# Mixture-of-experts feed-forward, rotary multi-head attention, then the feed-forward again

A Trainium2 kernel in raw Bass, and a series of changes to it. Each change is traced through the code, then its result is given.

The kernel runs `ffn(0)`, an attention over 8 batches of 256 rows with 16 heads, and `ffn(1)`, with one instruction stream per engine. In the feed-forward, rows are scattered to 23 slot tiles of sorted tokens and pass through their experts, while a shared expert runs over four chunks. The attention is a software pipeline of turns from -2 to 8. TensorE scores run ahead, VectorE reduces row maxima, the maxima are split into three bf16 columns of `parts`, and transposed scores go through ScalarE's `Exp` before `values` accumulates in `pvbank`. Buffers are mostly double by batch parity, the three `stbank` banks rotate, and counting semaphores such as `s_filled`, `m_split`, `st_filled` and `pv_done` order all engines.

## The inputs

The reference program's inputs, by name, type and shape:

~~~text
L0_attn_x: float32 [8, 256, 128]
L0_attn_W_q: float32 [128, 128]
L0_attn_W_k: float32 [128, 128]
L0_attn_W_v: float32 [128, 128]
L0_attn_W_o: float32 [128, 128]
L0_ffn_gate_w: float32 [8, 128]
L0_ffn_shared_gate: float32 [256, 128]
L0_ffn_shared_up: float32 [256, 128]
L0_ffn_shared_down: float32 [128, 256]
L0_ffn_r_gate: float32 [8, 256, 128]
L0_ffn_r_up: float32 [8, 256, 128]
L0_ffn_r_down: float32 [8, 128, 256]
~~~

## The kernel

This version passes the check below. Parts that the changes do not touch are left out, as marked.

~~~python
from contextlib import ExitStack
import concourse.bass as bass
from concourse import mybir
from concourse.alu_op_type import AluOpType as ALU
import numpy as np
ACT = mybir.ActivationFunctionType
AX = mybir.AxisListType
F32 = mybir.dt.float32
BF16 = mybir.dt.bfloat16
I32 = mybir.dt.int32
U32 = mybir.dt.uint32
P = 128
D = 128
B, L = 8, 256
H, DH = 16, 8
F = 256
E = 8
N = B * L
TILES = N // P
CHUNK = 4
CHUNKS = TILES // CHUNK
SLOT_TILES = TILES + E - 1
FIRST = (4, 12)
STEP = [(slice(0, f), slice(f, TILES)) for f in FIRST]
BEFORE_RSTD = 3
HELD = 4
SURE = FIRST[1] - (E - 1)
LOADS = [(0, 2), (2, SURE), (SURE, 8), (8, 12), (12, 16), (16, 20), (20, SLOT_TILES)]
HOME = [f + E - 1 for f in FIRST]
PIECES = [(0, 2), (2, 4), (4, 8), (8, 12), (12, 14), (14, TILES)]
LOAD_OF = [k for k, (j0, j1) in enumerate(LOADS) for j in range(j0, j1)]
ROW = D + 1
EPS = 1e-5
KROWS = 64
MCOL = 6 * DH
QUADS = H // 4
def build(nc, x_in, wqkv_in, wo_in, wgate_in, shgu_in, shdn_in, rgu_in, rdn_in, tab_in, tabb_in, out):
    ctx = ExitStack()
    with ctx:
        def sb(name, shape, dt):
            return ctx.enter_context(nc.sbuf_tensor(name, shape, dt))
        def sem(name):
            return ctx.enter_context(nc.semaphore(name))
        def sems(name, n):
            return [sem(f"{name}{i}") for i in range(n)]
# ... lines 46 to 111 left out
        xs_dram = nc.dram_tensor("xs_sorted", (SLOT_TILES * P, ROW), F32, kind="Internal").ap()
        xs_slots = xs_dram.rearrange("(j p) d -> p j d", p=P)
        y_dram = nc.dram_tensor("y_by_token", (N + SLOT_TILES * P, D), F32, kind="Internal").ap()
# ... lines 115 to 134 left out
        bank = [ctx.enter_context(nc.psum_tensor(f"bank{i}", [P, 512], F32)) for i in range(8)]
# ... lines 136 to 140 left out
        def logits_of(n, b):
            s = STEP[n][b]
            return logits_bank[n][b][:, 0:(s.stop - s.start) * E]
        def turned_bank(n, c):
            return bank[2 * n + c % 2]
# ... lines 146 to 167 left out
        a_stats, a_rstd, a_xn = sem("a_stats"), sem("a_rstd"), sem("a_xn")
        roped, rotated, part1, rem_ready, part2, part3, vx_ready = (sem(n) for n in ("roped", "rotated", "part1", "rem_ready", "part2", "part3", "vx_ready"))
        s_filled, s_reduced, m_split = sem("s_filled"), sem("s_reduced"), sem("m_split")
        qk_turned = [sems(f"qk_turned{half}", 2) for half in range(2)]
        st_filled, exp_done, pv_done, pv_copied = sem("st_filled"), sem("exp_done"), sem("pv_done"), sem("pv_copied")
        o_ready = sem("o_ready")
        first_turned, first_by_act, first_by_dve = (sem(n) for n in ("first_turned", "first_by_act", "first_by_dve"))
        class Steps:
            def __init__(self, eng, s):
                self.eng, self.s, self.n = eng, s, 0
            def note(self, ins):
                ins.then_inc(self.s, 1)
                self.n += 1
            def link(self, ins):
                ins.then_inc(self.s, 1)
                self.n += 1
                self.eng.wait_ge(self.s, self.n)
        HH = H // 2
        AHEAD = 5
        def part_at(u, t, q, rows):
            return parts[u][:, t, :, q, :, rows]
        def by_half(a_):
            return a_.rearrange("p (f h d) -> p f h d", f=2, d=DH)
        class Turn:
            def __init__(self, i):
                self.i, self.u, self.v = i, i % 2, 1 - i % 2
                has = lambda k: 0 <= i + k < B
                self.e, self.m, self.pr, self.nx, self.nx2, self.f = (has(k) for k in (0, 1, 2, 3, 4, -1))
            def unit(self, n):
                k = n + H - HH + AHEAD
                b, half, k = (self.i + k // H, k % H // HH, k % HH)
                return (b, half, k) if 0 <= b < B else None
            def early(self, late):
                c = self.i - late - (B - CHUNKS)
                return c if 0 <= c < CHUNKS - 1 else None
        def first_turns(t, q):
            rows = qkT[0][:, 0, q, :, t * P:(t + 1) * P]
            return rows, stbank[t + t * q][:].bitcast(BF16)[:, q * 512:(q + 1) * 512].rearrange("p (r s) -> p r s", r=4)
        def work_of(name):
            return work[uses.index(name) % 2]
        def st_bank(i, h):
            return (H * i + h) % 3
        def attention(turn):
            for i in range(-2, B + 1):
                turn(Turn(i))
        def routed(turn):
            for j in range(-1, SLOT_TILES + 1):
                turn(j, j % 2, lambda d, j=j: 0 <= j + d < SLOT_TILES)
        block = ctx.enter_context(nc.Block())
        @block.sync
        def _(sp):
            def turn_rows(b, half, t):
                u, s = b % 2, slice(t * P, (t + 1) * P)
                sp.wait_ge(part3, 2 * b + t + 1)
                if b >= 2:
                    sp.wait_ge(st_filled, H * (b - 2) + HH * (half + 1))
                sp.dma_start_transpose(
                    qkT[u][:, half, :, :, s].rearrange("p q r s -> p (q r) s"),
                    parts[u][:, t, half].rearrange("p q h c -> p (q h c)")).then_inc(qk_turned[half][u], 16)
            def attention_rows(batches):
                for b in batches:
                    for half in range(int(b == 0), 2):
                        for t in range(2):
                            turn_rows(b, half, t)
            xv = x_in.rearrange("p (c i d) -> c p i d", i=CHUNK, d=D)
            sp.dma_start(x[:, 0:CHUNK, :], xv[0]).then_inc(x_loaded[0], 16)
            sp.dma_start(tab[:], tab_in).then_inc(tab_loaded, 16)
            sp.dma_start(tabb[:], tabb_in).then_inc(tab_loaded, 16)
            sp.dma_start(wgate[:], wgate_in).then_inc(gate_loaded, 16)
            for c in range(1, CHUNKS):
# ... lines 238 to 246 left out
            for n in range(2):
# ... lines 248 to 258 left out
                for k, (i0, i1) in enumerate(PIECES):
# ... lines 260 to 263 left out
                    if i0 == FIRST[n]:
                        sp.wait_ge(y_scattered[1], 16 * sum(SLOT_TILES - h for h in HOME[:n + 1]))
                    sp.dma_start(yg[:, i0:i1, :], yv[:, i0:i1, :]).then_inc(y_loaded[k], 16)
                if n == 0:
# ... lines 268 to 274 left out
        def _(pool):
# ... lines 276 to 278 left out
            g.memset(zero[:], 0.0).then_inc(consts_set, 1)
            pool.wait_ge(consts_set, 2)
            def ffn_rstd(n, c):
                pool.wait_ge(ln_stats, n * CHUNKS + c + 1)
                s = slice(c * CHUNK, (c + 1) * CHUNK)
                st.link(g.tensor_scalar_add(rstd[:, s], meanvar[:, s, 1], EPS))
                g.tensor_tensor(rstd[:, s], rstd[:, s], neghalf[:, s], ALU.pow).then_inc(ln_rstd, 1)
            def scatter(n, b, tiles):
                pool.wait_ge(slot_ready, 2 * n + b + 1)
                pool.wait_ge(slots_cleared, 16 * (n + 1))
                first = STEP[n][b].start
                done = sum(STEP[m][b].stop - STEP[m][b].start for m in range(n))
                for i in tiles:
                    pool.wait_ge(xs_ready[b], done + i - first + 1)
                    g.indirect_dma_start(
                        xs_dram, bass.IndirectOffsetOnAxis(ap=slot[:, i:i + 1], axis=0), xs[:, i, :], None,
                        bounds_check=SLOT_TILES * P - 1, oob_is_err=False).then_inc(scattered[b], 16)
            def scatter_results(n):
                for j in range(SLOT_TILES):
# ... lines 298 to 309 left out
            scatter(0, 1, range(FIRST[0], TILES))
            pool.wait_ge(consts_set, 4)
            pool.wait_ge(buffers_cleared, 2)
            for u in range(2):
                v5 = vx[u][:].rearrange("p t (f s g) c -> p (t f) s g c", f=2, s=2)
                for s_ in range(2):
                    g.memset(v5[:, :, s_, :, 16 + s_:17 + s_], 1.0).then_inc(consts_set, 1)
                for t in range(2):
                    g.memset(part_at(u, t, 1, slice(MCOL, MCOL + 3)), 1.0).then_inc(consts_set, 1)
            def turn(T, piece=None):
                i, u, v = T.i, T.u, T.v
                def split_max(b, half):
                    w, h0 = b % 2, half * HH
                    pool.wait_ge(s_reduced, H * b + HH * half + HH)
                    m = negmax[:, w, :, h0:h0 + HH]
                    mc = [parts[w][:, :, half, 0, :, MCOL + k] for k in range(3)]
                    st.link(g.tensor_copy(mc[0], m))
                    st.link(g.tensor_tensor(mrem[:], m, mc[0], ALU.subtract))
                    st.link(g.tensor_copy(mc[1], mrem[:]))
                    g.tensor_tensor(mc[2], mrem[:], mc[1], ALU.subtract).then_inc(m_split, 1)
                def clear_max_parts():
                    pool.wait_ge(filled["mb"], i + 1)
                    for t in range(2):
                        g.memset(part_at(u, t, 0, slice(MCOL, MCOL + 3)), 0.0)
                def rotate(t):
                    pool.wait_ge(roped, 2 * (i + 2) + t + 1)
                    g.tensor_tensor(rot[:, t, :], rc[:, t, :], rs[:, t, :], ALU.add).then_inc(rotated, 1)
                def remainder(t):
                    pool.wait_ge(part1, 2 * (i + 2) + t + 1)
                    for q in range(2):
                        cols = slice(q * D, (q + 1) * D)
                        ins = g.tensor_tensor(by_half(rem[:, t, cols]), by_half(rot[:, t, cols]), part_at(u, t, q, slice(2 * DH, 3 * DH)), ALU.subtract)
                    ins.then_inc(rem_ready, 1)
                def third(t):
                    pool.wait_ge(part2, 2 * (i + 2) + t + 1)
                    for q, at in ((0, 3), (1, 0)):
                        ins = g.tensor_tensor(
                            part_at(u, t, q, slice(at * DH, (at + 1) * DH)), by_half(rem[:, t, q * D:(q + 1) * D]),
                            part_at(u, t, q, slice(5 * DH, 6 * DH)), ALU.subtract)
                    ins.then_inc(part3, 1)
                def values(t):
                    vs = vstage[:, v, t, :].rearrange("p (f s g d) -> p f s g d", f=2, s=2, g=4)
                    vd = vx[v][:, t].rearrange("p (f s g) c -> p f s g c", f=2, s=2)
                    for k in range(2):
                        ins = g.tensor_copy(vd[:, :, k, :, k * DH:(k + 1) * DH], vs[:, :, k])
                    if t == 1:
                        ins.then_inc(vx_ready, 1)
                def inverse_std():
                    pool.wait_ge(a_stats, i + 4)
                    st.link(g.tensor_scalar_add(rstd2[:, v, :], meanvar2[:, v, :, 1], EPS))
                    g.tensor_tensor(rstd2[:, v, :], rstd2[:, v, :], neghalf[:, 0:2], ALU.pow).then_inc(a_rstd, 1)
                def normalise_rows(t):
                    pool.wait_ge(a_rstd, i + 4)
                    g.tensor_scalar(xn2[:, v, t, :], x[:, 2 * (i + 3) + t, :], meanvar2[:, v, t, 0:1], rstd2[:, v, t:t + 1],
                                    ALU.subtract, ALU.mult).then_inc(a_xn, 1)
                def spread_values():
                    pool.wait_ge(emptied["qkv1"], i + 2)
                    if i >= 1:
                        pool.wait_ge(pv_done, 4 * i)
                    values(0)
                    values(1)
                if piece == "deviation":
                    inverse_std()
                    return
                if i == -2:
                    return
                if i == -1:
                    rotate(0)
                    rotate(1)
                    remainder(0)
                    remainder(1)
                    third(0)
                    third(1)
                    spread_values()
                    inverse_std()
                    normalise_rows(0)
                    normalise_rows(1)
                    return
                if T.e:
                    split_max(i, 1)
                if T.pr:
# ... lines 391 to 413 left out
            def beside_routed(j):
                if j == 13:
                    turn(Turn(-3), "deviation")
                if j == 15:
                    turn(Turn(-2), "deviation")
# ... lines 419 to 426 left out
        def _(act):
            a = nc.scalar
            def copy_chunk(n, c):
                act.wait_ge(xT_filled, n * CHUNKS + c + 1)
                a.copy(xnT[:, c * 512:(c + 1) * 512], turned_bank(n, c)[:]).then_inc(xT_copied, 1)
            def tanh(n, b):
                act.wait_ge(top_ready, 2 * n + b + 1)
                a.activation(tanh_half[:, STEP[n][b]], top[:, STEP[n][b]], ACT.Tanh, scale=0.5).then_inc(tanh_ready, 1)
            def scale(n, b, tiles):
                act.wait_ge(score_ready, 2 * n + b + 1)
                for i in tiles:
                    a.activation(xs[:, i, 0:D], xn[:, i, :], ACT.Copy, scale=score[:, i:i + 1]).then_inc(xs_ready[b], 1)
            def silu(n, c):
                act.wait_ge(sg_filled, n * CHUNKS + c + 1)
                if n * CHUNKS + c:
                    act.wait_ge(sh_ready, n * CHUNKS + c)
                for k in range(2):
                    ins = a.activation(sgate[:, k, :], gate_bank[k][:], ACT.Silu)
                    ins.then_inc(ssilu, 1)
            def ffn(n):
# ... lines 447 to 468 left out
                def copy_gT(j):
                    act.wait_ge(gT_filled, r + j + 1)
                    a.copy(xgT[:, j % 2, :], gT_bank[j % 2][:, 0:P]).then_inc(gT_copied, 1)
                def turn(j, u, has):
                    if has(1):
                        act.wait_ge(gu_filled, r + j + 2)
                        if r + j + 1 >= 2:
                            act.wait_ge(rh_ready, r + j)
                        a.activation(rsg[:, 1 - u, :], gu_bank[1 - u][:, 0:F], ACT.Silu).then_inc(rsilu, 1)
                    if has(3):
                        copy_gT(j + 3)
                    if has(0):
                        act.wait_ge(hT_filled, r + j + 1)
                        if r + j >= 2:
                            act.wait_ge(ry_filled, r + j - 1)
                        a.copy(rhT[:, u, :, :].rearrange("p k s -> p (k s)"), hT_bank[:, 0:2 * P]).then_inc(hT_copied, 1)
                    if n == 0 and j >= 21 and j < 23:
                        attention_turn(Turn(-2), j - 21)
                copy_gT(0)
                copy_gT(1)
                routed(turn)
            def attention_turn(T, piece=None):
                i, u, v = T.i, T.u, T.v
                def exponentials(h):
                    act.wait_ge(st_filled, 16 * i + h + 1)
                    if i >= 1 or h >= 8:
                        act.wait_ge(pv_done, 4 * i + (h // 4 - 1))
                    a.activation(probs[:, h % 8, :], stbank[st_bank(i, h)][:], ACT.Exp, scale=float(DH) ** -0.5).then_inc(exp_done, 1)
                def copy_queries(name):
                    w, seq, half = (u, i, 1) if name == "mb" else (v, i + 1, 0)
                    act.wait_ge(filled[name], seq + 1)
                    a.copy(qkT[w][:, half, 0].rearrange("p r s -> p (r s)"), work_of(name)[:].bitcast(BF16)).then_inc(emptied[name], 1)
                def part(t, rows, src, into, ready, done):
                    act.wait_ge(ready, 2 * (i + 2) + t + 1)
                    if ready is rotated and i >= 0:
                        act.wait_ge(filled["mb"], i + 1)
                    for q in range(2):
                        part_of = by_half(src[:, t, q * D:(q + 1) * D])
# ... lines 507 to 509 left out
                def copy_turned():
                    act.wait_ge(filled["xT"], i + 4)
                    a.copy(xnT2[:, v, :], work_of("xT")[:, 0:L]).then_inc(emptied["xT"], 1)
                first = lambda t: part(t, 3, rot, (slice(0, 6, 2), slice(1, 4)), rotated, part1)
                second = lambda t: part(t, 2, rem, (slice(1, 6, 4), slice(4, 6)), rem_ready, part2)
                if piece is not None:
                    first(piece)
                    return
                if i == -2:
                    second(0)
                    second(1)
                    copy_turned()
                    for t in range(2):
                        act.wait_ge(first_turned, t + 1)
                        for q in range(2 - t):
                            to, src = first_turns(t, q)
                            a.copy(to, src).then_inc(first_by_act, 1)
                    return
                for n in range(H):
                    if T.e:
                        exponentials(n)
                    if i == -1 and n == 10:
                        a.activation(table_use[:, 1:2], neghalf[:, 0:1], ACT.Exp)
                    if n == 2 and T.f:
                        act.wait_ge(pv_done, 4 * i)
                        a.copy(pvs[:].rearrange("p f s -> p (f s)"), pvbank[:]).then_inc(pv_copied, 1)
                    if i == B and n == 4:
                        silu(1, 0)
# ... lines 538 to 542 left out
                        second(0)
                    if n == (8 if i == -1 else 9) and T.pr:
                        second(1)
                    if n == 8 and T.f:
                        act.wait_ge(filled["oT"], i)
                        a.copy(oT[:], work_of("oT")[:, 0:L]).then_inc(emptied["oT"], 1)
                    if n == 12 and T.m:
                        copy_queries("ma")
                    if n == 14 and T.nx and i >= 0:
                        copy_turned()
                    if i == B - 1 and n == 11:
                        tanh(1, 0)
                    if i == B and n == 0:
                        a.activation(table_use[:, 2:3], neghalf[:, 0:1], ACT.Silu)
                        scale(1, 0, range(HELD))
            act.wait_ge(consts_set, 2)
            a.activation(table_use[:, 0:1], neghalf[:, 0:1], ACT.Silu)
            for u in range(2):
                a.copy(parts[u][:].bitcast(F32).rearrange("p t f q h c -> p (t f q h c)"), zero[:].to_broadcast([P, 2048])).then_inc(buffers_cleared, 1)
            ffn(0)
            attention(attention_turn)
            ffn(1)
        @block.vector
        def _(dve):
            v_ = nc.vector
            st = Steps(dve, dve_step)
            def normalise(o_, x_, mv, r_):
                return v_.tensor_scalar(o_, x_, mv, r_, ALU.subtract, ALU.mult)
            def moments(n, c):
                if n == 0:
                    dve.wait_ge(x_loaded[c], 16)
                else:
                    dve.wait_ge(emptied["wo"], 2 * c + 2)
                for i in range(c * CHUNK, (c + 1) * CHUNK):
                    ins = v_.bn_stats(stats[:, i, :], x[:, i, :])
                st.link(ins)
                for i in range(c * CHUNK, (c + 1) * CHUNK):
                    ins = v_.bn_aggr(meanvar[:, i, :], stats[:, i, :])
                ins.then_inc(ln_stats, 1)
            def normalise_chunk(n, c):
                dve.wait_ge(ln_rstd, n * CHUNKS + c + 1)
                for i in range(c * CHUNK, (c + 1) * CHUNK):
                    ins = normalise(xn[:, i, :], x[:, i, :], meanvar[:, i, 0:1], rstd[:, i:i + 1])
                    ins.then_inc(xn_ready, 1)
            def copy_chunk(n, c):
                dve.wait_ge(xT_filled, n * CHUNKS + c + 1)
                v_.tensor_copy(xnT[:, c * 512:(c + 1) * 512], turned_bank(n, c)[:]).then_inc(xT_copied, 1)
# ... lines 590 to 603 left out
            def weigh(n, b):
                s = STEP[n][b]
                dve.wait_ge(tanh_ready, 2 * n + b + 1)
                v_.tensor_scalar(score[:, s], tanh_half[:, s], 0.5, 0.5, ALU.mult, ALU.add).then_inc(score_ready, 1)
# ... lines 608 to 656 left out
                def shared_add(c):
                    dve.wait_ge(sy_filled, n * CHUNKS + c + 1)
                    s = slice(c * CHUNK, (c + 1) * CHUNK)
                    xc = x[:, s, :].rearrange("p i d -> p (i d)")
                    v_.scalar_tensor_tensor(out=xc, in0=down_bank[:], scalar=0.5, in1=xc, op0=ALU.mult, op1=ALU.add).then_inc(sy_added, 1)
# ... lines 662 to 693 left out
                def turn(j, u, has):
                    if has(1):
                        dve.wait_ge(rsilu, r + j + 2)
                        if r + j >= 1:
                            dve.wait_ge(hT_filled, r + j)
                        v_.tensor_tensor(rh[:, 1 - u, :], rsg[:, 1 - u, :], gu_bank[1 - u][:, F:2 * F], ALU.mult).then_inc(rh_ready, 1)
                    if has(-1):
                        dve.wait_ge(ry_filled, r + j)
                        v_.tensor_copy(ys[:, j - 1, :], ry_bank[:, 0:D]).then_inc(ys_ready, 1)
                    if n == 0:
                        beside_routed(j)
# ... lines 705 to 708 left out
            def add_experts(n, k):
                i0, i1 = PIECES[k]
                if i0 == 0:
                    dve.wait_ge(sy_added, CHUNKS * (n + 1))
                dve.wait_ge(y_loaded[k], 16 * (n + 1))
                v_.scalar_tensor_tensor(out=x[:, i0:i1, :], in0=yg[:, i0:i1, :], scalar=0.5, in1=x[:, i0:i1, :],
                                        op0=ALU.mult, op1=ALU.add).then_inc(ffn_added, i1 - i0)
            def turn(T, piece=None):
                i, u, v = T.i, T.u, T.v
                def copy_queries(name):
                    w, seq, half = (u, i, 1) if name == "mb" else (v, i + 1, 0)
                    dve.wait_ge(filled[name], seq + 1)
                    v_.tensor_copy(qkT[w][:, half, 0].rearrange("p r s -> p (r s)"), work_of(name)[:].bitcast(BF16)).then_inc(emptied[name], 1)
                def maxima(b, half, k):
                    w, h0 = b % 2, half * HH
                    dve.wait_ge(s_filled, H * b + HH * half + k + 1)
                    v_.tensor_reduce(negmax[:, w, :, h0 + k], sbank[(h0 + k) % 2][:].rearrange("p (t s) -> p t s", t=2),
                                     AX.X, ALU.max, negate=True).then_inc(s_reduced, 1)
                def rope(t):
                    name = f"qkv{t}"
                    dve.wait_ge(filled[name], i + 3)
                    if i >= -1:
                        dve.wait_ge(rotated, 2 * (i + 1) + t + 1)
                    bk = work_of(name)
                    qk = bk[:, 0:2 * D]
                    heads = lambda a_: a_.rearrange("p (h d) -> p h d", d=DH)
                    pairs = lambda a_: a_.rearrange("p (h r two) -> p h r two", r=DH // 2, two=2)
                    sn = sin[:, t, :].rearrange("p (r two) -> p r two", two=2)
                    v_.tensor_tensor(heads(rc[:, t, :]), heads(qk), cos[:, t, :].unsqueeze(1).to_broadcast([P, 2 * H, DH]), ALU.mult)
                    for odd in range(2):
                        ins = v_.tensor_tensor(pairs(rs[:, t, :])[:, :, :, odd], pairs(qk)[:, :, :, 1 - odd],
                                               sn[:, :, odd].unsqueeze(1).to_broadcast([P, 2 * H, DH // 2]), ALU.mult)
                    ins.then_inc(roped, 1)
                    if i >= 0:
                        dve.wait_ge(vx_ready, i + 1)
                    v_.tensor_copy(vstage[:, u, t, :], bk[:, 2 * D:3 * D]).then_inc(emptied[name], 1)
                def tile(t, w=1):
                    return x[:, bass.ds(t, w), :].rearrange("p a d -> p (a d)")
                def moments_of(k, w):
                    dve.wait_ge(ffn_added, 2 * (i + k) + 2)
                    for t in range(2):
                        ins = v_.bn_stats(stats2[:, t, :], tile(2 * (i + k) + t))
                    st.link(ins)
                    for t in range(2):
                        ins = v_.bn_aggr(meanvar2[:, w, t, :], stats2[:, t, :])
                    ins.then_inc(a_stats, 1)
                def divide():
# ... lines 756 to 761 left out
                    for k in range(2):
                        ins = v_.tensor_tensor(ov[:, :, k], bk[:, :, :, k * DH:(k + 1) * DH],
                                               rv[:, :, :, k].unsqueeze(3).to_broadcast([P, 4, 4, DH]), ALU.mult)
                    ins.then_inc(emptied["back"], 1)
                def normalise_batch():
                    dve.wait_ge(a_rstd, i + 4)
# ... lines 768 to 770 left out
                def add_attention():
                    dve.wait_ge(filled["wo"], i)
                    v_.tensor_tensor(tile(2 * (i - 1), 2), work_of("wo")[:, 0:L], tile(2 * (i - 1), 2), ALU.add).then_inc(emptied["wo"], 1)
                def copy_turned():
                    dve.wait_ge(filled["xT"], i + 4)
                    v_.tensor_copy(xnT2[:, v, :], work_of("xT")[:, 0:L]).then_inc(emptied["xT"], 1)
                if piece == "rows":
                    add_experts(0, i + 3)
# ... lines 779 to 786 left out
                def rotate(t):
                    dve.wait_ge(roped, t + 1)
                    v_.tensor_tensor(rot[:, t, :], rc[:, t, :], rs[:, t, :], ALU.add).then_inc(rotated, 1)
# ... lines 790 to 795 left out
                def third(t):
                    dve.wait_ge(part2, t + 1)
                    for q, at in ((0, 3), (1, 0)):
                        ins = v_.tensor_tensor(
                            part_at(u, t, q, slice(at * DH, (at + 1) * DH)), by_half(rem[:, t, q * D:(q + 1) * D]),
                            part_at(u, t, q, slice(5 * DH, 6 * DH)), ALU.subtract)
                    ins.then_inc(part3, 1)
                if piece == "rope":
                    rope(0)
# ... lines 805 to 814 left out
                    return
                if i == -2:
                    remainder(1)
                    third(0)
                    third(1)
                    return
                def split_first():
                    dve.wait_ge(s_reduced, HH)
                    m = negmax[:, 0, :, 0:HH]
                    mc = [parts[0][:, :, 0, 0, :, MCOL + k] for k in range(3)]
                    st.link(v_.tensor_copy(mc[0], m))
                    st.link(v_.tensor_tensor(mrem[:], m, mc[0], ALU.subtract))
                    st.link(v_.tensor_copy(mc[1], mrem[:]))
                    v_.tensor_tensor(mc[2], mrem[:], mc[1], ALU.subtract).then_inc(m_split, 1)
                if i == -1:
                    rope(0)
                    dve.wait_ge(first_turned, 2)
                    to, src = first_turns(1, 1)
                    v_.tensor_copy(to, src).then_inc(first_by_dve, 1)
                    rope(1)
                for n in range(H):
                    if T.unit(n):
                        maxima(*T.unit(n))
                    if i == 0 and n == 9:
                        add_experts(0, 3)
# ... lines 840 to 850 left out
                    if i == B - 1 and n == 13:
                        weigh(1, 0)
                        place(1, 0)
                    if n == 15 and T.early(0) is not None:
                        moments(1, T.early(0))
                    if i == -1 and n == 10:
                        split_first()
                        add_experts(0, 2)
                        moments_of(3, v)
                    if n == 2 and T.pr and i >= 0:
                        rope(0)
                    if n == 4 and T.pr and i >= 0:
                        rope(1)
# ... lines 864 to 904 left out
        def _(pe):
            t_ = nc.tensor
            def mm(o_, l, r, start=True, stop=True, **k):
                return t_.matmul(o_, l, r, start=start, stop=stop, **k)
            def turn_chunk(n, c):
# ... lines 910 to 945 left out
            def shared_up(n, c):
                k0 = n * CHUNKS + c
                if k0:
                    pe.wait_ge(sh_ready, k0)
                for k in range(2):
                    mm(up_bank[k][:], shgu[:, F + k * P:F + (k + 1) * P], xnT[:, c * 512:(c + 1) * 512]).then_inc(su_filled, 1)
            def shared_down(n, c):
                k0 = n * CHUNKS + c
# ... lines 954 to 961 left out
            def ffn(n):
# ... lines 963 to 982 left out
                else:
                    shared_gate(n, 1)
                    shared_up(n, 1)
                    pe.wait_ge(emptied["wo"], B)
                    shared_down(n, 0)
                    turn_chunk(n, CHUNKS - 1)
# ... lines 989 to 1005 left out
                def turn_g(j):
                    if j < 2 or LOAD_OF[j] != LOAD_OF[j - 1]:
                        pe.wait_ge(xg_loaded[LOAD_OF[j]], 16 * (n + 1))
                    if r + j >= 2:
                        pe.wait_ge(gT_copied, r + j - 1)
                    t_.transpose(gT_bank[j % 2][:, 0:P], xg[:, j, 0:D], ident).then_inc(gT_filled, 1)
                def turn(j, u, has):
                    if has(1):
                        pe.wait_ge(gT_copied, r + j + 2)
                        if r + j >= 1:
                            pe.wait_ge(rh_ready, r + j)
                        mm(gu_bank[1 - u][:], xgT[:, 1 - u, :], rgu[:, bass.ds(experts[j + 1] * (2 * F), 2 * F)]).then_inc(gu_filled, 1)
                    if has(3):
                        turn_g(j + 3)
                    if has(0):
                        pe.wait_ge(rh_ready, r + j + 1)
                        if r + j >= 1:
                            pe.wait_ge(hT_copied, r + j)
                        for k in range(2):
                            ins = t_.transpose(hT_bank[:, k * P:(k + 1) * P], rh[:, u, k * P:(k + 1) * P], ident)
                        ins.then_inc(hT_filled, 1)
                    if has(-1):
                        v = 1 - u
                        pe.wait_ge(hT_copied, r + j)
                        if r + j >= 2:
                            pe.wait_ge(ys_ready, r + j - 1)
                        for k in range(2):
                            ins = mm(ry_bank[:, 0:D], rhT[:, v, k, :], rdn[:, bass.ds(experts[j - 1] * (2 * D) + k * D, D)], start=(k == 0), stop=(k == 1))
                        ins.then_inc(ry_filled, 1)
                    if n == 0 and j == 18:
                        pe.wait_ge(sy_added, CHUNKS)
                        attention_turn(Turn(-3), "rows")
                    if n == 0 and j == 19:
                        pe.wait_ge(aw_loaded, 32)
                        attention_turn(Turn(-2), "project")
# ... lines 1041 to 1043 left out
            def attention_turn(T, piece=None):
                i, u, v = T.i, T.u, T.v
                def work_bank(name):
                    at = uses.index(name)
                    for back in range(2, 3 * len(uses), 2):
                        before_ = uses[(at - back) % len(uses)]
                        seq = i - (back - at + len(uses) - 1) // len(uses) + lag[before_]
                        if 0 <= seq < B:
                            pe.wait_ge(emptied[before_], seq + 1)
                            break
                    return work_of(name)
                def turn_parts(name):
                    w, half = (u, 1) if name == "mb" else (v, 0)
                    to = work_bank(name)[:].bitcast(BF16)
                    for pair in range(4):
                        for t in range(2):
                            at = (2 * pair + t) * P
                            ins = t_.transpose(to[:, at:at + P], parts[w][:, t, half, 0, 2 * pair:2 * pair + 2, :].rearrange("p a c -> p (a c)"), identb)
                    ins.then_inc(filled[name], 1)
                def turn_first(t):
                    pe.wait_ge(part3, t + 1)
                    for q in range(2):
                        to = stbank[t + t * q][:].bitcast(BF16)
                        for pair in range(4):
                            at = (4 * q + pair) * P
                            ins = t_.transpose(to[:, at:at + P], parts[0][:, t, 0, q, 2 * pair:2 * pair + 2, :].rearrange("p a c -> p (a c)"), identb)
                    ins.then_inc(first_turned, 1)
                def scores(b, half, k):
                    at = H * b + HH * half + k
                    if at == 0:
                        pe.wait_ge(first_by_act, 3)
                        pe.wait_ge(first_by_dve, 1)
                    elif k == 0:
                        pe.wait_ge(qk_turned[half][b % 2], 32 * (b // 2 + (half or b % 2)))
                    if at >= 2:
                        pe.wait_ge(s_reduced, at - 1)
                def score_part(b, half, k, t):
                    rows, at = slice(k % 2 * KROWS, (k % 2 + 1) * KROWS), H * b + HH * half + k
                    ins = mm(sbank[at % 2][:, t * L:(t + 1) * L], qkT[b % 2][rows, half, 0, k // 2, t * P:(t + 1) * P], qkT[b % 2][rows, half, 1, k // 2, :])
                    if t:
                        ins.then_inc(s_filled, 1)
                def scores_t(h):
                    if h % HH == 0:
                        pe.wait_ge(emptied[("ma", "mb")[h // HH]], i + 1)
                    if H * i + h >= 3:
                        pe.wait_ge(exp_done, H * i + h - 2)
                def score_t_part(h, k):
                    rows, half, r = slice(h % 2 * KROWS, (h % 2 + 1) * KROWS), h // HH, h % HH // 2
                    ins = mm(stbank[st_bank(i, h)][:, k * L:(k + 1) * L], qkT[u][rows, half, 1, r, k * P:(k + 1) * P], qkT[u][rows, half, 0, r, :])
                    if k:
                        ins.then_inc(st_filled, 1)
                def values(b, k):
                    if k == 0:
                        pe.wait_ge(vx_ready, b + 1)
                        if b >= 1:
                            pe.wait_ge(pv_copied, b)
                    pe.wait_ge(exp_done, H * b + 4 * k + 4)
                    f_, s2 = k // 2, k % 2
                    for c in range(2):
                        for g in range(4):
                            h = 4 * k + g
                            ins = mm(pvbank[32 * g:32 * g + 32, f_ * L:(f_ + 1) * L], vx[b % 2][:, c, h, :],
                                     probs[:, h % 8, c * L:(c + 1) * L], start=(s2 == 0 and c == 0), stop=(s2 == 1 and c == 1))
                    ins.then_inc(pv_done, 1)
                def unread(n):
                    if n < 7:
                        to = work[1]
                        pe.wait_ge(emptied["wo"], i - 1)
                    elif n < 10:
                        to = bank[2]
                        pe.wait_ge(xT_copied, CHUNKS + 3)
                    else:
                        to = work[0]
                        pe.wait_ge(emptied["oT"], i)
                    mm(to[:, 0:TABB_COLS], onesb, tabb[:])
                def project(t):
                    w = work_bank(f"qkv{t}")
                    if t == 0:
                        pe.wait_ge(emptied["xT"], i + 3)
                    mm(w[:, 0:3 * D], xnT2[:, u, t * P:(t + 1) * P], wqkv[:]).then_inc(filled[f"qkv{t}"], 1)
                def turn_back():
                    w = work_bank("back")
# ... lines 1126 to 1129 left out
                def turn_out():
                    w = work_bank("oT")
                    pe.wait_ge(emptied["back"], i)
                    for t in range(2):
                        ins = t_.transpose(w[:, t * P:(t + 1) * P], oatt[:, t, :], ident)
                    ins.then_inc(filled["oT"], 1)
                def project_out():
                    w = work_bank("wo")
                    pe.wait_ge(emptied["oT"], i)
                    for t in range(2):
                        ins = mm(w[:, t * P:(t + 1) * P], oT[:, t * P:(t + 1) * P], wo[:])
                    ins.then_inc(filled["wo"], 1)
                def turn_normalised():
                    w = work_bank("xT")
                    pe.wait_ge(a_xn, 2 * (i + 3) + 2)
                    for t in range(2):
                        ins = t_.transpose(w[:, t * P:(t + 1) * P], xn2[:, v, t, :], ident)
                    ins.then_inc(filled["xT"], 1)
                if piece == "rows":
                    turn_normalised()
                    return
                if piece == "project":
                    project(0)
                    project(1)
                    return
                if i == -2:
                    turn_normalised()
                    return
                if i == -1:
                    turn_first(0)
                    project(0)
                    turn_first(1)
                    project(1)
                for n in range(H):
                    unit = T.unit(n)
                    if unit:
                        scores(*unit)
                        score_part(*unit, 0)
                    if T.e:
                        scores_t(n)
                        score_t_part(n, 0)
                    if unit:
                        score_part(*unit, 1)
                    if T.e:
                        score_t_part(n, 1)
                    if i == B - 1 and n == 4:
                        for c in range(2):
                            pe.wait_ge(s_reduced, H * B)
                            turn_chunk(1, c)
                    if i == B - 1 and n == 6:
                        turn_chunk(1, 2)
# ... lines 1181 to 1184 left out
                    if i == B and n == 4:
                        pe.wait_ge(exp_done, H * B)
                        shared_gate(1, 0)
                    if i == B and n == 6:
# ... lines 1189 to 1194 left out
                    if n == 5 and T.e:
                        pe.wait_ge(m_split, 2 * i + 2)
                        turn_parts("mb")
                    if n in (6, 10, 14) and T.e:
# ... lines 1199 to 1201 left out
                    if n == (4 if i == B else 7) and T.f:
                        turn_back()
                    if n == 9 and T.f:
                        turn_out()
                    if n == 11 and T.f:
                        project_out()
                    if n == 13 and T.m:
                        pe.wait_ge(m_split, 2 * (i + 1) + 1)
                        turn_parts("ma")
                    if n == 15 and T.nx:
                        turn_normalised()
            expert_regs = [pe.alloc_register(f"expert{k}") for k in range(SLOT_TILES)]
            ffn(0)
            for s_ in (gT_copied, rh_ready, hT_copied, ys_ready):
                pe.wait_ge(s_, SLOT_TILES)
            attention(attention_turn)
            ffn(1)
TAB_COLS = P + 4 * DH + 4 * E + 2 * E * E + E + SLOT_TILES + TILES + SLOT_TILES
TABB_COLS = 3 * P
def tables():
# ... lines 1222 to 1227 left out
    row = lambda a: np.tile(np.asarray(a, f).reshape(1, -1), (P, 1))
# ... lines 1229 to 1234 left out
def kernel(L0_attn_x, L0_attn_W_q, L0_attn_W_k, L0_attn_W_v, L0_attn_W_o, L0_ffn_gate_w, L0_ffn_shared_gate,
# ... lines 1236 to 1256 left out
    aps = [nc.dram_tensor("in_" + k, v.shape, mybir.dt.from_np(v.dtype), kind="ExternalInput").ap() for k, v in arrays.items()]
    out = nc.dram_tensor("out_x", (P, TILES * D), F32, kind="ExternalOutput").ap()
# ... lines 1259 to 1262 left out
~~~

## The check

Each version is built for the chip and then run in the instruction-level simulator with its race detector on. The run must end, and the outputs must be finite and agree with the reference within bounds. A version can fail by a data race (a PSUM bank conflict among them), a semaphore race, a deadlock, NaN or inf, wrong values, a read of memory that it has not written, or a refusal by the build. The simulator fills memory that was never written with NaN and refuses most reads of bytes that still belong to an earlier tile.

## Change 1, to the kernel above

~~~diff
--- before.py
+++ after.py
@@ -171,7 +171,6 @@
         qk_turned = [sems(f"qk_turned{half}", 2) for half in range(2)]
         st_filled, exp_done, pv_done, pv_copied = sem("st_filled"), sem("exp_done"), sem("pv_done"), sem("pv_copied")
         o_ready = sem("o_ready")
-        first_turned, first_by_act, first_by_dve = (sem(n) for n in ("first_turned", "first_by_act", "first_by_dve"))
         class Steps:
             def __init__(self, eng, s):
                 self.eng, self.s, self.n = eng, s, 0
@@ -200,9 +199,6 @@
             def early(self, late):
                 c = self.i - late - (B - CHUNKS)
                 return c if 0 <= c < CHUNKS - 1 else None
-        def first_turns(t, q):
-            rows = qkT[0][:, 0, q, :, t * P:(t + 1) * P]
-            return rows, stbank[t + t * q][:].bitcast(BF16)[:, q * 512:(q + 1) * 512].rearrange("p (r s) -> p r s", r=4)
         def work_of(name):
             return work[uses.index(name) % 2]
         def st_bank(i, h):
@@ -226,7 +222,7 @@
                     parts[u][:, t, half].rearrange("p q h c -> p (q h c)")).then_inc(qk_turned[half][u], 16)
             def attention_rows(batches):
                 for b in batches:
-                    for half in range(int(b == 0), 2):
+                    for half in range(2):
                         for t in range(2):
                             turn_rows(b, half, t)
             xv = x_in.rearrange("p (c i d) -> c p i d", i=CHUNK, d=D)
@@ -381,6 +377,7 @@
                     third(0)
                     third(1)
                     spread_values()
+                    split_max(0, 0)
                     inverse_std()
                     normalise_rows(0)
                     normalise_rows(1)
@@ -519,11 +516,6 @@
                     second(0)
                     second(1)
                     copy_turned()
-                    for t in range(2):
-                        act.wait_ge(first_turned, t + 1)
-                        for q in range(2 - t):
-                            to, src = first_turns(t, q)
-                            a.copy(to, src).then_inc(first_by_act, 1)
                     return
                 for n in range(H):
                     if T.e:
@@ -548,7 +540,7 @@
                         a.copy(oT[:], work_of("oT")[:, 0:L]).then_inc(emptied["oT"], 1)
                     if n == 12 and T.m:
                         copy_queries("ma")
-                    if n == 14 and T.nx and i >= 0:
+                    if n == 13 and T.nx and i >= 0:
                         copy_turned()
                     if i == B - 1 and n == 11:
                         tanh(1, 0)
@@ -818,19 +810,8 @@
                     third(0)
                     third(1)
                     return
-                def split_first():
-                    dve.wait_ge(s_reduced, HH)
-                    m = negmax[:, 0, :, 0:HH]
-                    mc = [parts[0][:, :, 0, 0, :, MCOL + k] for k in range(3)]
-                    st.link(v_.tensor_copy(mc[0], m))
-                    st.link(v_.tensor_tensor(mrem[:], m, mc[0], ALU.subtract))
-                    st.link(v_.tensor_copy(mc[1], mrem[:]))
-                    v_.tensor_tensor(mc[2], mrem[:], mc[1], ALU.subtract).then_inc(m_split, 1)
                 if i == -1:
                     rope(0)
-                    dve.wait_ge(first_turned, 2)
-                    to, src = first_turns(1, 1)
-                    v_.tensor_copy(to, src).then_inc(first_by_dve, 1)
                     rope(1)
                 for n in range(H):
                     if T.unit(n):
@@ -854,7 +835,6 @@
                     if n == 15 and T.early(0) is not None:
                         moments(1, T.early(0))
                     if i == -1 and n == 10:
-                        split_first()
                         add_experts(0, 2)
                         moments_of(3, v)
                     if n == 2 and T.pr and i >= 0:
@@ -1060,21 +1040,10 @@
                             at = (2 * pair + t) * P
                             ins = t_.transpose(to[:, at:at + P], parts[w][:, t, half, 0, 2 * pair:2 * pair + 2, :].rearrange("p a c -> p (a c)"), identb)
                     ins.then_inc(filled[name], 1)
-                def turn_first(t):
-                    pe.wait_ge(part3, t + 1)
-                    for q in range(2):
-                        to = stbank[t + t * q][:].bitcast(BF16)
-                        for pair in range(4):
-                            at = (4 * q + pair) * P
-                            ins = t_.transpose(to[:, at:at + P], parts[0][:, t, 0, q, 2 * pair:2 * pair + 2, :].rearrange("p a c -> p (a c)"), identb)
-                    ins.then_inc(first_turned, 1)
                 def scores(b, half, k):
                     at = H * b + HH * half + k
-                    if at == 0:
-                        pe.wait_ge(first_by_act, 3)
-                        pe.wait_ge(first_by_dve, 1)
-                    elif k == 0:
-                        pe.wait_ge(qk_turned[half][b % 2], 32 * (b // 2 + (half or b % 2)))
+                    if k == 0:
+                        pe.wait_ge(qk_turned[half][b % 2], 32 * (b // 2 + 1))
                     if at >= 2:
                         pe.wait_ge(s_reduced, at - 1)
                 def score_part(b, half, k, t):
@@ -1156,9 +1125,7 @@
                     turn_normalised()
                     return
                 if i == -1:
-                    turn_first(0)
                     project(0)
-                    turn_first(1)
                     project(1)
                 for n in range(H):
                     unit = T.unit(n)
~~~

Batch 0's first half is turned by the DMA transposes of `turn_rows`, its maxima are split by `split_max(0, 0)` on GpSimd, and ScalarE's `copy_turned` moves to `n == 13`. Two things are to be checked: whether every `qk_turned` wait in `scores` counts exactly the transposes its operands need, and whether `filled["xT"]` can reach `i + 4` before ScalarE's later exponentials run.

`attention_rows` now calls `turn_rows` for both halves of every batch. Each call adds 16 to `qk_turned[half][b % 2]`, so `t` = 0 and 1 give 32 per batch and half. Up to batch `b`, `b // 2 + 1` batches share that semaphore, which is what `32 * (b // 2 + 1)` asks for: 32 for batches 0 and 1, 64 for 2 and 3. A later batch cannot fill the count early, because for `b >= 2` its transposes wait for `st_filled` of batch `b - 2`, whose scores have passed their own wait by then. With `split_first` gone, `split_max(0, 0)` alone supplies the first `m_split` step, after `s_reduced` reaches 8.

`turn_normalised` raises `filled["xT"]` to 1, 2 and 3 in turns -3, -2 and -1, then to `i + 4` in turn `i` at `n == 15`. At `n == 13` ScalarE has already issued `exponentials(13)`, which makes 16i + 14 in all. `scores_t(14)` and `scores_t(15)` ask `exp_done` for 16i + 12 and 16i + 13. `values` asks for multiples of four, and a request for 16i + 16 before that point would already stall the kernel above, whose `copy_turned` comes ahead of `exponentials(15)`. TensorE therefore reaches `n == 15` without heads 14 and 15 of the exponentials, and `copy_turned` is released.

Verdict: it passes the check.

Result: the version passed the check.

## Change 2, to the kernel above

~~~diff
--- before.py
+++ after.py
@@ -1062,8 +1062,8 @@
                     ins.then_inc(filled[name], 1)
                 def turn_first(t):
                     pe.wait_ge(part3, t + 1)
+                    to = stbank[t][:].bitcast(BF16)
                     for q in range(2):
-                        to = stbank[t + t * q][:].bitcast(BF16)
                         for pair in range(4):
                             at = (4 * q + pair) * P
                             ins = t_.transpose(to[:, at:at + P], parts[0][:, t, 0, q, 2 * pair:2 * pair + 2, :].rearrange("p a c -> p (a c)"), identb)
~~~

In `turn_first` the transposes for both values of `q` now go into `stbank[t]`, while `first_turns` keeps its bank expression. Two things are to be checked: whether the `q = 0` and `q = 1` transposes occupy disjoint columns of `stbank[t]`, and whether each copy through `first_turns(t, q)` reads the bank that `turn_first` filled for that `t` and `q`.

For `q = 0` the transposes land at bf16 columns 0 to 511 of `stbank[t]`, for `q = 1` at `(4 * q + pair) * P` = 512 to 1023. The columns are disjoint, and when `first_turned` reaches 2, `stbank[1]` holds both parts of `t = 1`.

`first_turns(t, q)` reads `stbank[t + t * q]`. That is bank 0 of the three for (0, 0) and (0, 1), bank 1 for (1, 0) and bank 2 for (1, 1). The three ScalarE copies match what `turn_first` wrote. VectorE's copy, `first_turns(1, 1)`, reads columns 512 to 1023 of `stbank[2]`, which `turn_first` no longer writes; the attention's own first write there is head 2 of `score_t_part`. Every semaphore still counts normally, so VectorE copies what an earlier phase left in that bank.

The destination is `qkT[0][:, 0, 1, :, 128:256]`: batch 0's keys 128 to 255 for heads 0 to 7. `score_part` and `score_t_part` both use index 1, and `copy_queries` rewrites only index 0. Half the heads of batch 0 attend with foreign keys, so its output values are wrong.

Verdict: it gives wrong values.

Result: the version gave wrong values.

~~~text
output 0 (8, 256, 128): relative error 3.727e-02 (under 2e-2 is asked for); farthest at (0, 30, 4): 0.10083580017089844 for -1.1964186429977417
~~~

## Change 3, to the kernel above

~~~diff
--- before.py
+++ after.py
@@ -546,7 +546,7 @@
                     if n == 8 and T.f:
                         act.wait_ge(filled["oT"], i)
                         a.copy(oT[:], work_of("oT")[:, 0:L]).then_inc(emptied["oT"], 1)
-                    if n == 12 and T.m:
+                    if n == (10 if i == -1 else 12) and T.m:
                         copy_queries("ma")
                     if n == 14 and T.nx and i >= 0:
                         copy_turned()
@@ -1010,6 +1010,11 @@
                         pe.wait_ge(gT_copied, r + j - 1)
                     t_.transpose(gT_bank[j % 2][:, 0:P], xg[:, j, 0:D], ident).then_inc(gT_filled, 1)
                 def turn(j, u, has):
+                    if n == 0 and j == SLOT_TILES - 1:
+                        pe.wait_ge(gT_copied, SLOT_TILES)
+                    if n == 0 and j >= SLOT_TILES - 1:
+                        for _ in range(3):
+                            mm(gT_bank[0][:, 0:TABB_COLS], onesb, tabb[:])
                     if has(1):
                         pe.wait_ge(gT_copied, r + j + 2)
                         if r + j >= 1:
@@ -1068,6 +1073,12 @@
                             at = (4 * q + pair) * P
                             ins = t_.transpose(to[:, at:at + P], parts[0][:, t, 0, q, 2 * pair:2 * pair + 2, :].rearrange("p a c -> p (a c)"), identb)
                     ins.then_inc(first_turned, 1)
+                def turn_parts_ahead():
+                    pe.wait_ge(m_split, 2 * (i + 1) + 1)
+                    turn_parts("ma")
+                def unread_ahead(k):
+                    for _ in range(k):
+                        mm(pvbank[:, 0:TABB_COLS], onesb, tabb[:])
                 def scores(b, half, k):
                     at = H * b + HH * half + k
                     if at == 0:
@@ -1082,14 +1093,15 @@
                     ins = mm(sbank[at % 2][:, t * L:(t + 1) * L], qkT[b % 2][rows, half, 0, k // 2, t * P:(t + 1) * P], qkT[b % 2][rows, half, 1, k // 2, :])
                     if t:
                         ins.then_inc(s_filled, 1)
-                def scores_t(h):
+                def scores_t(b, h):
                     if h % HH == 0:
-                        pe.wait_ge(emptied[("ma", "mb")[h // HH]], i + 1)
-                    if H * i + h >= 3:
-                        pe.wait_ge(exp_done, H * i + h - 2)
-                def score_t_part(h, k):
+                        pe.wait_ge(emptied[("ma", "mb")[h // HH]], b + 1)
+                    if H * b + h >= 3:
+                        pe.wait_ge(exp_done, H * b + h - 2)
+                def score_t_part(b, h, k):
+                    u = b % 2
                     rows, half, r = slice(h % 2 * KROWS, (h % 2 + 1) * KROWS), h // HH, h % HH // 2
-                    ins = mm(stbank[st_bank(i, h)][:, k * L:(k + 1) * L], qkT[u][rows, half, 1, r, k * P:(k + 1) * P], qkT[u][rows, half, 0, r, :])
+                    ins = mm(stbank[st_bank(b, h)][:, k * L:(k + 1) * L], qkT[u][rows, half, 1, r, k * P:(k + 1) * P], qkT[u][rows, half, 0, r, :])
                     if k:
                         ins.then_inc(st_filled, 1)
                 def values(b, k):
@@ -1153,6 +1165,7 @@
                     project(1)
                     return
                 if i == -2:
+                    unread_ahead(4)
                     turn_normalised()
                     return
                 if i == -1:
@@ -1162,16 +1175,27 @@
                     project(1)
                 for n in range(H):
                     unit = T.unit(n)
+                    if i == -1 and n >= 3:
+                        unread_ahead(1)
+                    if i == -1 and n == 13:
+                        unread_ahead(3)
+                        turn_parts_ahead()
+                        unread_ahead(4)
+                        for h in range(3):
+                            scores_t(0, h)
+                            score_t_part(0, h, 0)
+                            score_t_part(0, h, 1)
+                    own = T.e and (i or n >= 3)
                     if unit:
                         scores(*unit)
                         score_part(*unit, 0)
-                    if T.e:
-                        scores_t(n)
-                        score_t_part(n, 0)
+                    if own:
+                        scores_t(i, n)
+                        score_t_part(i, n, 0)
                     if unit:
                         score_part(*unit, 1)
-                    if T.e:
-                        score_t_part(n, 1)
+                    if own:
+                        score_t_part(i, n, 1)
                     if i == B - 1 and n == 4:
                         for c in range(2):
                             pe.wait_ge(s_reduced, H * B)
@@ -1205,9 +1229,8 @@
                         turn_out()
                     if n == 11 and T.f:
                         project_out()
-                    if n == 13 and T.m:
-                        pe.wait_ge(m_split, 2 * (i + 1) + 1)
-                        turn_parts("ma")
+                    if n == 13 and T.e and T.m:
+                        turn_parts_ahead()
                     if n == 15 and T.nx:
                         turn_normalised()
             expert_regs = [pe.alloc_register(f"expert{k}") for k in range(SLOT_TILES)]
~~~

TensorE issues batch 0's first three transposed scores in turn -1, adds filler matmuls into `gT_bank[0]` and `pvbank`, and ScalarE's first `copy_queries("ma")` moves to `n == 10`. Two things are to be checked: whether the filler matmuls overwrite only data no engine still needs, and whether `filled["ma"]`, `emptied["ma"]`, `st_filled` and `exp_done` are reached in the order the moved work waits for them.

`SLOT_TILES` is 23, and `copy_gT` adds one to `gT_copied` per tile. TensorE waits for 23 at `j` = 22 before its first filler, and `turn_g(j + 3)` ends at `j` = 19, so `gT_bank[0]` holds nothing unread. The `pvbank` fillers run in turns -2 and -1, after TensorE's waits on `gT_copied`, `rh_ready`, `hT_copied` and `ys_ready`. `values(0, 0)` needs four exponentials of turn 0, and its groups open with `start`, which overwrites per the Trainium skill's page on PSUM. ScalarE reads `pvbank` only from turn 1.

At `n == 13` of turn -1 `m_split` reaches 1 through `split_first` at `n == 10`, after scores already issued. `turn_parts("ma")` raises `filled["ma"]` to 1, ScalarE's copy raises `emptied["ma"]` to 1, and `scores_t(0, 0)` asks for that. Heads 0 to 2 skip the `exp_done` wait and use the three `stbank` banks, drained under `first_by_act` and `first_by_dve`. `u = b % 2` selects `qkT[0]`. They raise `st_filled` to 3, `own` skips them in turn 0, and head 3 waits for `exp_done` at 1, which `exponentials(0)` can supply.

Verdict: it passes the check.

Result: the version passed the check.

## Change 4, on top of change 3

~~~diff
--- before.py
+++ after.py
@@ -854,7 +854,6 @@
                     if n == 15 and T.early(0) is not None:
                         moments(1, T.early(0))
                     if i == -1 and n == 10:
-                        split_first()
                         add_experts(0, 2)
                         moments_of(3, v)
                     if n == 2 and T.pr and i >= 0:
@@ -1010,11 +1009,6 @@
                         pe.wait_ge(gT_copied, r + j - 1)
                     t_.transpose(gT_bank[j % 2][:, 0:P], xg[:, j, 0:D], ident).then_inc(gT_filled, 1)
                 def turn(j, u, has):
-                    if n == 0 and j == SLOT_TILES - 1:
-                        pe.wait_ge(gT_copied, SLOT_TILES)
-                    if n == 0 and j >= SLOT_TILES - 1:
-                        for _ in range(3):
-                            mm(gT_bank[0][:, 0:TABB_COLS], onesb, tabb[:])
                     if has(1):
                         pe.wait_ge(gT_copied, r + j + 2)
                         if r + j >= 1:
~~~

The VectorE call to `split_first` in turn -1 is removed, as are the filler matmuls into `gT_bank[0]` and their `gT_copied` wait in the routed `turn`. Two things are to be checked: whether the remaining `gT_copied` waits order every later use of the `gT_bank` banks, and whether `m_split` reaches the count `turn_parts_ahead` awaits in turn -1, with batch 0's maxima columns written.

`turn_g(j)` writes `gT_bank[j % 2]` after `gT_copied` reaches `r + j - 1`, when tile `j - 2` has left that bank. The gate and up matmul waits for `r + j + 2`, and TensorE waits for 23 on `gT_copied` before the attention. The removed fillers left nothing that is read, so this place holds.

In turn -1 GpSimd ends with `normalise_rows(1)` and returns without a `split_max`. With `split_first` uncalled, `m_split` is still 0 when turn 0 begins there, and its first producer, `split_max(0, 1)`, waits for `s_reduced` at 16.

In turn -1 TensorE's unit at step `n` is batch 0's score `n - 3`. At `n == 13` it has issued scores 0 to 9 and enters `turn_parts_ahead`, which waits for `m_split` at 1 before the eleventh score. VectorE reduces ten and waits for `s_filled` at 11, so `s_reduced` stays at 10 and GpSimd never gets 16. ScalarE meanwhile waits in `copy_queries("ma")` for `filled["ma"]` at 1, behind TensorE's wait. TensorE waits on GpSimd, GpSimd on VectorE and VectorE on TensorE: a deadlock.

Verdict: it deadlocks.

Result: the version deadlocked.

~~~text
DeadlockException: Deadlock detected!
simulate(): machine quiescent with 34 timeline(s) still parked — deadlock:
  core 0 I-105: parked on SemWait { wait: SyncWait { sync_type: semaphore, id: 188, ant_name: Some("part3"), wait_mode: sem_ge_imm, wait_value: Some(5), wait_reg: None }, receive_overhead_ns: 0 }
  core 0 I-1240: parked on SemWait { wait: SyncWait { sync_type: semaphore, id: 170, ant_name: Some("filled_ma"), wait_mode: sem_ge_imm, wait_value: Some(1), wait_reg: None }, receive_overhead_ns: 8 }
  core 0 I-1242: parked on DeviceAcquire { device: Engine { engine: Activation, component: WAIT_STAGE }, role: OTHER, parts: DeviceParts { mask: 65535, mode: 0 } }
  core 0 I-1244: parked on DeviceAcquire { device: Engine { engine: Activation, component: WAIT_STAGE }, role: OTHER, parts: DeviceParts { mask: 65535, mode: 0 } }
[cut]
~~~
